# A change to a kernel

A Trainium2 kernel in raw Bass. Each change is traced through the code before it is run; then its result is given, and at the end why.

## The inputs

The reference program's inputs, by name, type and shape:

~~~text
x: float32 [64, 128, 128]
adj: float32 [64, 128, 128]
nodemask: float32 [64, 128]
L0_gnn_W: float32 [128, 128]
L0_gnn_a: float32 [4, 64]
L1_gnn_eps: float32 [1]
L1_gnn_W1: float32 [128, 256]
L1_gnn_b1: float32 [256]
L1_gnn_W2: float32 [256, 128]
L1_gnn_b2: float32 [128]
L2_gnn_weight: float32 [128, 128]
L2_gnn_bias: float32 [128]
L3_gnn_weight: float32 [5, 128, 128]
L3_gnn_w_ih: float32 [384, 128]
L3_gnn_w_hh: float32 [384, 128]
L3_gnn_b_ih: float32 [384]
L3_gnn_b_hh: float32 [384]
~~~

## The kernel

This version passes the check below. Parts that the changes do not touch are left out, as marked.

~~~python
from contextlib import ExitStack
import concourse.bass as bass
from concourse import mybir
from concourse.alu_op_type import AluOpType as ALU
ACT = mybir.ActivationFunctionType
AXIS = mybir.AxisListType
F32 = mybir.dt.float32
F16 = mybir.dt.float16
BF16 = mybir.dt.bfloat16
I32 = mybir.dt.int32
GRAPHS, NODES, DIM = 64, 128, 128
HEADS = 4
HEAD_DIM = DIM // HEADS
HIDDEN = 256
GRU_STEPS = 5
GATES = 3
GROUP = 4
GROUPS = GRAPHS // GROUP
COLS = GROUP * NODES
STREAMS = 2
PAIRS = GROUPS // STREAMS
BANKS = 4
SLOTS = STREAMS * GRU_STEPS
LOOP_FROM = 2
EPS = 1e-5
SLOPE = 0.2
MASKED = -(2.0 ** 120)
LO_ROW = 32
SCALE_EXP = 12
SCORE_EXP = 7
LEAST = 2.0 ** -60
def mm(nc, out, lhsT, rhs, start=True, stop=True):
    return nc.tensor.matmul(out, lhsT, rhs, start=start, stop=stop)
def build(nc, io):
    with ExitStack() as ctx:
        def sb(name, shape, dt=F32):
            return ctx.enter_context(nc.sbuf_tensor(name, shape, dt))
        t = {}
        t["x"] = sb("x_all", [128, GRAPHS, DIM])
        t["edges"] = sb("edges", [128, GRAPHS, NODES], F16)
        t["h0T"] = sb("h0T", [128, GRAPHS, NODES])
        t["ident"] = sb("ident", [128, 128])
        t["ident16"] = sb("ident16", [128, 128], F16)
# ... lines 44 to 55 left out
        t["gru_w"] = sb("gru_w", [128, 2, GRU_STEPS + 1, GATES * DIM], F16)
        t["gates_b"] = sb("gates_b", [128, 9])
        t["mask"] = sb("mask", [128, GRAPHS])
        psum = ctx.enter_context(nc.psum_tensor("psum", [128, STREAMS, BANKS, 512], F32))
        prologue(nc, io, t, psum)
        first_layers(nc, io, t, psum)
        gru_layer(nc, io, t, psum)
B_R, B_Z, B_NZ, B_IN, B_HN, UNSCALE, N_UNSCALE, SCALE, E_UNSCALE = range(9)
def prologue(nc, io, t, psum):
    with ExitStack() as ctx:
        def sb(name, shape, dt=F32):
            return ctx.enter_context(nc.sbuf_tensor(name, shape, dt))
        def sem(name):
            return ctx.enter_context(nc.semaphore(name))
# ... lines 70 to 89 left out
        turned = sem("weights_transposed")
# ... lines 91 to 96 left out
        P = psum[:, :, :, :].rearrange("p s b c -> p (s b) c")
# ... lines 98 to 119 left out
        @block.sync
        def _(sp):
            for out, in_ in loads:
                sp.dma_start(out, in_).then_inc(loaded, 16)
            with nc.allow_non_contiguous_dma(reason="bias vectors of 256 or 384 numbers, one per partition"):
                for out, in_ in columns:
                    sp.dma_start(out, in_).then_inc(loaded, 16)
        @block.gpsimd
        def _(pool):
            for k, eye in enumerate((t["ident"], t["ident16"], t["identb"])):
                pool.memset(eye[:, :], 0.0).then_inc(glink, 1)
                pool.wait_ge(glink, k + 1)
                pool.affine_select(out=eye[:, :], in_=eye[:, :], compare_op=ALU.not_equal, fill=1.0, base=0,
                                   pattern=[[-1, 128]], channel_multiplier=1).then_inc(made, 1)
            pool.memset(ones[:, :], 1.0).then_inc(made, 1)
            links = 3
            for pick, row in ((t["pick_i"], 0), (t["pick_j"], HEADS)):
                pool.memset(pick[:, :, :], 0.0).then_inc(glink, 1)
                links += 1
                for part in (0, LO_ROW):
                    pool.wait_ge(glink, links)
                    pool.affine_select(out=pick[:, :, :], in_=pick[:, :, :], compare_op=ALU.not_equal, fill=1.0,
                                       base=-(row + part), pattern=[[-1, HEADS], [0, 128]],
                                       channel_multiplier=1).then_inc(glink, 1)
                    links += 1
        @block.tensor
        def _(pe):
            pe.wait_ge(made, 4)
            pe.wait_ge(loaded, all_loaded)
            sources = [gw[:, l, :] for l in range(GRU_STEPS)] + [wi[:, k, :] for k in range(GATES)] + \
                      [wh[:, k, :] for k in range(GATES)]
            for k, src in enumerate(sources):
                nc.tensor.transpose(P[:, k // 4, k % 4 * 128:(k % 4 + 1) * 128], src, t["ident"][:, :])
            nc.tensor.transpose(P[:, 2, 384:384 + GRAPHS], nm[:, :], t["ident"][0:64, 0:64]).then_inc(turned, 1)
            pe.wait_ge(kept, 1)
            for l in range(GRU_STEPS):
                last = mm(nc, P[:, 3 + l, 0:GATES * DIM], gwT[:, l, :], wiT[:, :])
            last.then_inc(fused, 1)
            pe.wait_ge(maxed, 1)
            nc.tensor.transpose(P[0:1, 0, 0:128], top[:, 0:1], t["ident"][:, :])
            nc.tensor.transpose(P[0:1, 0, 128:256], top[:, 1:2], t["ident"][:, :]).then_inc(scale_step, 1)
            pe.wait_ge(maxed, 2)
            mm(nc, P[:, 1, 0:2], ones[:, :], top1[:, 0:2]).then_inc(scale_step, 1)
        @block.vector
        def _(dve):
# ... lines 165 to 182 left out
            linked(v.tensor_copy(gb[:, B_IN:B_IN + 1], bi[:, 2:3]))
            dve.wait_ge(turned, 1)
            v.tensor_copy(gwT[:, 0:4, :], P[:, 0, :].rearrange("p (l e) -> p l e", l=4))
            v.tensor_copy(gwT[:, 4, :], P[:, 1, 0:128])
# ... lines 187 to 193 left out
            v.tensor_reduce(top[:, 0:1], gf[:, :, :].rearrange("p l c -> p (l c)"), AXIS.X, ALU.max,
                            apply_absolute_value=True).then_inc(maxed, 1)
            dve.wait_ge(scale_step, 1)
            linked(v.tensor_reduce(top1[:, 2:4], P[0:1, 0, 0:256].rearrange("p (k c) -> p k c", k=2), AXIS.X, ALU.max))
            v.tensor_scalar(top1[:, 0:2], top1[:, 2:4], LEAST, None, ALU.max).then_inc(maxed, 1)
            dve.wait_ge(scale_step, 2)
            for k, (exp, scale, unscale) in enumerate(((SCALE_EXP, gb[:, SCALE:SCALE + 1], gb[:, UNSCALE:UNSCALE + 1]),
# ... lines 201 to 216 left out
def first_layers(nc, io, t, psum):
    with ExitStack() as ctx:
        def one(name, shape, dt=F32):
            return ctx.enter_context(nc.sbuf_tensor(name, shape, dt))
        def two(name, shape, dt=F32):
            return [one(f"{name}{s}", shape, dt) for s in range(2)]
        def sem(name):
            return ctx.enter_context(nc.semaphore(name))
        LAYERS = range(4)
# ... lines 226 to 249 left out
        passed = {e: sem(f"{e}_passed") for e in ("vector", "scalar", "gpsimd")}
# ... lines 251 to 282 left out
        z_psum = [sem(f"z_psum{n}") for n in range(2)]
        z_ready = [sem(f"z_ready{n}") for n in range(2)]
# ... lines 285 to 290 left out
        B_LATE, B_TURN, B_HW, B_WIDE = 4, 5, 6, 7
        P = psum[:, :, :, :].rearrange("p s b c -> p (s b) c")
        BACKS = 4
        class Group:
            def __init__(self, p, q, back):
                self.p, self.q, self.back = p, q, back
                self.number = p * 2 + (q - back)
# ... lines 298 to 314 left out
        def slots(eng, slot):
            def one_slot(p, q):
                def at(back):
                    group = Group(p, q, back)
                    return group if group.exists else None
                slot(at)
            for p in range(LOOP_FROM):
                for q in range(2):
                    one_slot(p, q)
            with eng.Fori(LOOP_FROM, GROUPS // 2) as p:
                for q in range(2):
                    one_slot(p, q)
            for q in range(BACKS - 1):
                one_slot(GROUPS // 2, q)
# ... lines 329 to 340 left out
        def _(sp):
            def load(p, first):
                for q in range(2):
                    group = Group(p, q, 0)
                    if not first:
                        sp.wait_ge(x_loaded[q], 16 * p)
                    sp.dma_start(xs(group), io["x"][group.all].rearrange("g n d -> n g d")).then_inc(x_loaded[q], 16)
                    if not first:
                        sp.wait_ge(adjT_psum, group.before(2).count)
                        sp.wait_ge(gone_ready, group.before(2).count)
                        sp.wait_ge(edges_ready, group.before(2).count)
                    sp.dma_start(adj[q][:, :, :], io["adj"][group.all].rearrange("g n m -> n g m"))\
                        .then_inc(adj_loaded[q], 16)
            load(0, True)
            with sp.Fori(1, GROUPS // 2) as p:
                load(p, False)
        @block.gpsimd
        def _(pool):
            wait_apart = apart(pool, "gpsimd")
            def add_self(group):
                pool.wait_ge(adjT_ready, group.count)
                if group.before(2).exists:
                    pool.wait_ge(z_psum[0], group.before(2).count)
                pool.tensor_tensor(adjT1[group.odd][:, :, :], adjT[group.odd][:, :, :],
                                   t["self_eye"][:, :].unsqueeze(1).to_broadcast([128, GROUP, 128]), ALU.add)\
                    .then_inc(adjT1_ready, 1)
            def bias(group, n, b):
                wait_apart(y_ready[n + 1], group.count)
                pool.tensor_tensor(xs(group), xs(group), b[:, :].unsqueeze(1).to_broadcast([128, GROUP, DIM]), ALU.add)\
                    .then_inc(biased[n], 1)
            def less_max(group, g):
                pool.wait_ge(max_done, group.graph_count(g))
                pool.tensor_tensor(prob[:, g, :, :], prob[:, g, :, :],
                                   top[:, g, :].unsqueeze(2).to_broadcast([128, HEADS, NODES]),
                                   ALU.subtract).then_inc(shifted, 1)
            def add_attended(group):
                wait_apart(att_done, group.count)
                pool.tensor_tensor(xs(group), xs(group), att[:, :, :, :].rearrange("p g h d -> p g (h d)"), ALU.add)\
                    .then_inc(x_attended, 1)
            def slot(at):
                if at(1):
                    add_self(at(1))
                if at(2):
                    bias(at(2), 1, t["b3"])
                if at(0):
                    less_max(at(0), 0)
                    less_max(at(0), 1)
                    less_max(at(0), 2)
                if at(1):
                    bias(at(1), 0, t["b2"])
                if at(0):
                    less_max(at(0), 3)
                    add_attended(at(0))
            pool.memset(eps_col[:, :], EPS).then_inc(constants, 1)
            for s in range(2):
                pool.memset(hW[s][:, :, :, HEAD_DIM:], 1.0).then_inc(constants, 1)
            pool.wait_ge(constants, 3)
            slots(pool, slot)
# ... lines 399 to 402 left out
                    last = nc.tensor.transpose(P[:, bank, g * 128:(g + 1) * 128], src[:, g, :], t["ident"][:, :])
# ... lines 404 to 438 left out
                    last = nc.tensor.transpose(P[:, g, h * 128:(h + 1) * 128], prob[:, g, h, :], t["ident"][:, :])
# ... lines 440 to 448 left out
            def neighbours(group, n, bank, near, signal):
                pe.wait_ge(y_ready[n + 1], group.count)
                pe.wait_ge(signal, group.count)
                if n == 1:
                    wait_users(pe, (h0T_kept, group.before(1)))
                for g in range(GROUP):
                    last = mm(nc, P[:, bank, g * 128:(g + 1) * 128], y[n + 1][:, g, :], near[:, g, :])
                last.then_inc(z_psum[n], 1)
# ... lines 457 to 481 left out
            def slot(at):
                if at(1):
                    turn_prob(at(1), 2)
                if at(2):
                    out_0(at(2))
                if at(0):
                    turn_y0(at(0))
                if at(1):
                    turn_prob(at(1), 3)
                    for g in range(GROUP):
                        attend(at(1), g)
                if at(0):
                    score_terms(at(0))
                if at(1):
                    turn_adj(at(1))
                if at(3):
                    turn_y3(at(3))
                if at(0):
                    scores(at(0), 0)
                    scores(at(0), 1)
                    scores(at(0), 2)
                if at(2):
                    neighbours(at(2), 1, B_LATE, adjT[at(2).odd], adjT_ready)
                if at(0):
                    scores(at(0), 3)
                    project(at(0))
                if at(2):
                    out_1(at(2))
                if at(1):
                    neighbours(at(1), 0, B_TURN, adjT1[at(1).odd], adjT1_ready)
                if at(0):
                    turn_prob(at(0), 0)
                if at(1):
                    hidden(at(1), 0, B_WIDE)
                    hidden(at(1), 1, B_TURN)
                if at(0):
                    turn_prob(at(0), 1)
            pe.wait_ge(constants, 3)
            slots(pe, slot)
        @block.scalar
        def _(act):
            a = nc.scalar
            wait_apart = apart(act, "scalar")
            def rstd_of(group, n):
                act.wait_ge(var_ready[n], group.count)
                a.activation(log_var[n][:, :], mean_var[n][:, :, 1], ACT.Ln, bias=eps_col[:, 0:1]).then_inc(log_done[n], 1)
                act.wait_ge(log_done[n], group.count)
                a.activation(rstd[n][:, :], log_var[n][:, :], ACT.Exp, scale=-0.5).then_inc(rstd_ready[n], 1)
            def normalise(group, n):
                wait_apart(shift_ready[n], group.count)
# ... lines 532 to 535 left out
            def keep_hT(group):
                act.wait_ge(yT_psum, group.count)
                if group.before(1).exists:
                    act.wait_ge(e_psum, group.before(1).count)
                    act.wait_ge(hW_psum, group.before(1).count)
                a.activation(hT[:, :], P[:, B_TURN, :], ACT.Relu).then_inc(hT_ready, 1)
            def keep_e(group):
                act.wait_ge(e_psum, group.count)
                if group.before(2).exists:
                    act.wait_ge(score_ready, group.before(2).graph_count(GROUP - 1))
                a.copy(e_parts[group.odd][:, :], P[:, B_WIDE, :]).then_inc(e_hi, 1)
            def keep_hW(group):
                act.wait_ge(hW_psum, group.count)
                if group.before(2).exists:
                    act.wait_ge(att_psum, group.before(2).count)
                a.copy(hW[group.odd][:, :, :, 0:HEAD_DIM],
                       P[:, B_HW, :].rearrange("p (g h d) -> p g h d", g=GROUP, h=HEADS)).then_inc(hW_ready, 1)
            def keep_adjT(group):
                act.wait_ge(adjT_psum, group.count)
                if group.before(2).exists:
                    act.wait_ge(z_psum[1], group.before(2).count)
                a.copy(flat(adjT[group.odd][:, :, :]), P[:, B_TURN, :]).then_inc(adjT_ready, 1)
            def slope(group, g):
                act.wait_ge(score_ready, group.graph_count(g))
                a.activation(prob[:, g, :, :].rearrange("p h m -> p (h m)"), P[:, g, :], ACT.Copy, scale=SLOPE)\
                    .then_inc(sloped, 1)
            def exponential(group, g):
                act.wait_ge(shifted, group.graph_count(g))
                a.activation(prob[:, g, :, :], prob[:, g, :, :], ACT.Exp, scale=t["gates_b"][:, E_UNSCALE:E_UNSCALE + 1])\
                    .then_inc(exp_done, 1)
            def keep_probT(group, g):
                act.wait_ge(probT_psum, group.graph_count(g))
                a.copy(probT[:, g, :, :].rearrange("p h n -> p (h n)"), P[:, g, :]).then_inc(probT_act, 1)
            def keep_z(group, n, bank):
                act.wait_ge(z_psum[n], group.count)
                a.copy(flat(zT[n][:, :, :]), P[:, bank, :]).then_inc(z_ready[n], 1)
            def keep_hidden(group, k, bank):
                act.wait_ge(hid_psum[k], group.count)
                a.activation(hid[:, k, :], P[:, bank, :], ACT.Relu, bias=t["b1"][:, k:k + 1]).then_inc(hid_ready[k], 1)
            def slot(at):
                if at(1):
                    exponential(at(1), 1)
# ... lines 578 to 619 left out
            act.preload_act_table_set("natural_log_exp_and_others")
            act.wait_ge(constants, 3)
            slots(act, slot)
        @block.vector
        def _(dve):
            v = nc.vector
            wait_apart = apart(dve, "vector")
            def moments(group, n, signal, count):
                wait_apart(signal, count)
# ... lines 629 to 655 left out
                v.tensor_scalar(t["edges"][:, group.all, :], adj[group.odd][:, :, :], 0.0, None, ALU.not_equal)\
                    .then_inc(edges_ready, 1)
            def keep_e_lo(group):
                dve.wait_ge(e_hi, group.count)
                v.tensor_tensor(e_parts[group.odd][LO_ROW:2 * LO_ROW, :], P[LO_ROW:2 * LO_ROW, B_WIDE, :],
                                e_parts[group.odd][LO_ROW:2 * LO_ROW, :], ALU.subtract).then_inc(e_lo, 1)
            def leaky(group, g):
                row = prob[:, g, :, :].rearrange("p h m -> p (h m)")
# ... lines 664 to 671 left out
            def divide(group):
# ... lines 673 to 676 left out
                v.tensor_tensor(att[:, :, :, :], sums[:, :, :, 0:HEAD_DIM],
                                rsum[:, :, :].unsqueeze(3).to_broadcast([128, GROUP, HEADS, HEAD_DIM]),
                                ALU.mult).then_inc(att_done, 1)
            def add_out(group, n, bank):
                dve.wait_ge(out_psum[n], group.count)
                dve.wait_ge(biased[n], group.count)
                v.tensor_tensor(xs(group), P[:, bank, :].rearrange("p (g d) -> p g d", g=GROUP), xs(group), ALU.add)\
                    .then_inc(x_added[n], 1)
            def keep_h0T(group):
                dve.wait_ge(h0T_psum, group.count)
                v.tensor_copy(t["h0T"][:, group.all, :], P[:, B_LATE, :].rearrange("p (g n) -> p g n", g=GROUP))\
                    .then_inc(h0T_kept, 1)
            def slot(at):
                if at(1):
                    row_max(at(1), 2)
# ... lines 692 to 734 left out
            slots(dve, slot)
def gru_layer(nc, io, t, psum):
    with ExitStack() as ctx:
        def pair(name, shape, dt=F32):
            return [ctx.enter_context(nc.sbuf_tensor(f"{name}{s}", shape, dt)) for s in range(STREAMS)]
        def sem(name):
            return ctx.enter_context(nc.semaphore(name))
        h = pair("h", [128, COLS])
        hp = pair("h_parts", [128, 2, COLS], F16)
        hn = pair("h_nodes", [128, 2, GROUP, DIM], F16)
        tp = pair("t_parts", [128, 2, COLS], F16)
        r = pair("r", [128, COLS])
        z = pair("z", [128, COLS])
        zc = pair("zc", [128, COLS])
        zh = pair("zh", [128, COLS])
        cand = pair("cand", [128, COLS])
        new = pair("new", [128, COLS])
        out = pair("out", [128, GROUP, DIM])
        hi_ready = sem("hi_ready")
        lo_ready = sem("lo_ready")
        turned = sem("turned")
        nodes_ready = sem("nodes_ready")
        t_psum = sem("t_psum")
        t_hi = sem("t_hi")
        t_lo = sem("t_lo")
        r_psum = sem("r_psum")
        z_psum = sem("z_psum_gru")
        n_psum = sem("n_psum")
        r_ready = sem("r_ready")
        z_ready = sem("z_ready_gru")
        zc_ready = sem("zc_ready")
        zh_ready = sem("zh_ready")
        gated = sem("gated")
        summed = sem("summed")
        cand_ready = sem("cand_ready")
        mixed = sem("mixed")
        h_ready = sem("h_ready")
        back_psum = sem("back_psum")
        out_ready = sem("out_ready")
        stored = [sem(f"stored{s}") for s in range(STREAMS)]
        R, Z, N, T = range(BANKS)
        LAST = SLOTS - STREAMS
        gb = t["gates_b"]
        def col(i):
            return gb[:, i:i + 1]
        def at(p, k):
            return (p - 1, k + SLOTS) if k < 0 else (p + 1, k - SLOTS) if k >= SLOTS else (p, k)
        def nth(p, k):
            return p * SLOTS + (k + 1)
        def group_nth(p, s):
            return p * STREAMS + (s + 1)
        def group(p, s):
            return bass.ds(p * (STREAMS * GROUP) + s * GROUP, GROUP)
        def by_graph(x):
            return x.rearrange("p (g n) -> p g n", g=GROUP)
        def h_in(p, k):
            return t["h0T"][:, group(p, k), :] if k < STREAMS else by_graph(h[k % 2][:, :])
        def pairs(eng, pair_of_slots):
            pair_of_slots(0, False, True)
            with eng.Fori(1, PAIRS - 1) as p:
                pair_of_slots(p, True, True)
            pair_of_slots(PAIRS - 1, True, False)
        block = ctx.enter_context(nc.Block())
        @block.tensor
        def _(pe):
            def gate(bank, which, step, parts, terms, start=False, stop=False):
                for n, (w, m) in enumerate(terms):
                    last = mm(nc, bank, t["gru_w"][:, w, step, which * DIM:(which + 1) * DIM], parts[:, m, :],
                              start and n == 0, stop and n == len(terms) - 1)
                return last
            HI, LO = [(0, 0), (1, 0)], [(0, 1)]
            def back(p, s):
                pe.wait_ge(h_ready, nth(p, LAST + s))
                for g in range(GROUP):
                    last = nc.tensor.transpose(psum[:, s, N, g * 128:(g + 1) * 128], h[s][:, g * 128:(g + 1) * 128],
                                               t["ident"][:, :])
                last.then_inc(back_psum, 1)
            def slot(p, k, before):
                s, step = k % 2, k // 2
                bank = [psum[:, s, b, :] for b in range(BANKS)]
                turn = bank[T].bitcast(F16).rearrange("p (m g c) -> p m g c", m=2, g=GROUP)
                if k < STREAMS and before:
                    back(p - 1, s)
                pe.wait_ge(hi_ready, nth(p, k))
                for g in range(GROUP):
                    nc.tensor.transpose(turn[:, 0, g, :], hp[s][:, 0, g * 128:(g + 1) * 128], t["ident16"][:, :])
                gate(bank[R], 0, GRU_STEPS, hp[s], HI, start=True)
                pe.wait_ge(lo_ready, nth(p, k))
                for g in range(GROUP):
                    last = nc.tensor.transpose(turn[:, 1, g, :], hp[s][:, 1, g * 128:(g + 1) * 128], t["ident16"][:, :])
                last.then_inc(turned, 1)
                gate(bank[R], 0, GRU_STEPS, hp[s], LO)
                gate(bank[Z], 1, GRU_STEPS, hp[s], HI + LO, start=True)
                pe.wait_ge(nodes_ready, nth(p, k))
                for g in range(GROUP):
                    for m in range(2):
                        last = mm(nc, bank[T][:, g * 128:(g + 1) * 128], hn[s][:, m, g, :],
                                  t["edges"][:, p * (STREAMS * GROUP) + (s * GROUP + g), :], m == 0, m == 1)
                last.then_inc(t_psum, 1)
                if k < STREAMS and before:
                    pe.wait_ge(out_ready, group_nth(p - 1, s))
                gate(bank[N], 2, GRU_STEPS, hp[s], HI + LO, start=True, stop=True)
                pe.wait_ge(t_hi, nth(p, k))
                gate(bank[R], 0, step, tp[s], HI)
                gate(bank[Z], 1, step, tp[s], HI[:1])
                pe.wait_ge(t_lo, nth(p, k))
                gate(bank[R], 0, step, tp[s], LO, stop=True).then_inc(r_psum, 1)
                gate(bank[Z], 1, step, tp[s], HI[1:] + LO, stop=True).then_inc(z_psum, 1)
                gate(bank[T], 2, step, tp[s], HI + LO, start=True, stop=True).then_inc(n_psum, 1)
            def pair_of_slots(p, before, after):
                for k in range(SLOTS):
                    slot(p, k, before)
            pairs(pe, pair_of_slots)
            for s in range(STREAMS):
                back(PAIRS - 1, s)
        @block.scalar
        def _(act):
            def candidate(p, k):
                act.wait_ge(summed, nth(p, k))
                nc.scalar.activation(cand[k % 2][:, :], new[k % 2][:, :], ACT.Tanh, bias=col(B_IN), scale=col(UNSCALE))\
                    .then_inc(cand_ready, 1)
            def pair_of_slots(p, before, after):
                for k in range(SLOTS):
                    s = k % 2
                    if k or before:
                        candidate(*at(p, k - 1))
                    act.wait_ge(t_psum, nth(p, k))
                    nc.scalar.copy(tp[s][:, 0, :], psum[:, s, T, :]).then_inc(t_hi, 1)
                    act.wait_ge(r_psum, nth(p, k))
                    nc.scalar.activation(r[s][:, :], psum[:, s, R, :], ACT.Sigmoid, bias=col(B_R), scale=col(UNSCALE))\
                        .then_inc(r_ready, 1)
                    act.wait_ge(z_psum, nth(p, k))
                    nc.scalar.activation(z[s][:, :], psum[:, s, Z, :], ACT.Sigmoid, bias=col(B_Z), scale=col(UNSCALE))\
                        .then_inc(z_ready, 1)
                    nc.scalar.activation(zc[s][:, :], psum[:, s, Z, :], ACT.Sigmoid, bias=col(B_NZ),
                                         scale=col(N_UNSCALE)).then_inc(zc_ready, 1)
            act.preload_act_table_set("sigmoid_and_others")
            pairs(act, pair_of_slots)
            candidate(PAIRS - 1, SLOTS - 1)
        @block.gpsimd
        def _(pool):
            with pool.Fori(0, PAIRS) as p:
                for k in range(SLOTS):
                    s = k % 2
                    pool.wait_ge(z_ready, nth(p, k))
                    pool.tensor_tensor(by_graph(zh[s][:, :]), by_graph(z[s][:, :]), h_in(p, k), ALU.mult)\
                        .then_inc(zh_ready, 1)
                    pool.wait_ge(mixed, nth(p, k))
                    pool.wait_ge(zh_ready, nth(p, k))
                    pool.tensor_tensor(h[s][:, :], cand[s][:, :], zh[s][:, :], ALU.add).then_inc(h_ready, 1)
        @block.vector
        def _(dve):
            v = nc.vector
            def split_hi(p, k):
                hi = hp[k % 2][:, 0, :]
                if k < STREAMS:
                    v.tensor_copy(by_graph(hi), h_in(p, k)).then_inc(hi_ready, 1)
                else:
                    dve.wait_ge(mixed, nth(p, k - STREAMS))
                    dve.wait_ge(zh_ready, nth(p, k - STREAMS))
                    v.tensor_tensor(hi, cand[k % 2][:, :], zh[k % 2][:, :], ALU.add).then_inc(hi_ready, 1)
            def split_lo(p, k):
                if k >= STREAMS:
                    dve.wait_ge(h_ready, nth(p, k - STREAMS))
                dve.wait_ge(hi_ready, nth(p, k))
                v.tensor_tensor(by_graph(hp[k % 2][:, 1, :]), h_in(p, k), by_graph(hp[k % 2][:, 0, :]), ALU.subtract)\
                    .then_inc(lo_ready, 1)
            def add_input(p, k):
                s = k % 2
                dve.wait_ge(gated, nth(p, k))
                dve.wait_ge(n_psum, nth(p, k))
                v.tensor_tensor(new[s][:, :], psum[:, s, T, :], r[s][:, :], ALU.add).then_inc(summed, 1)
            def mix(p, k):
                s = k % 2
                dve.wait_ge(cand_ready, nth(p, k))
                dve.wait_ge(zc_ready, nth(p, k))
                v.tensor_tensor(cand[s][:, :], cand[s][:, :], zc[s][:, :], ALU.mult).then_inc(mixed, 1)
            def finish(p, s):
                dve.wait_ge(back_psum, group_nth(p, s))
                dve.wait_ge(stored[s], 16 * p + 16)
                for g in range(GROUP):
                    graph = p * (STREAMS * GROUP) + (s * GROUP + g)
                    last = v.scalar_tensor_tensor(out[s][:, g, :], psum[:, s, N, g * 128:(g + 1) * 128],
                                                  t["mask"][:, bass.ds(graph, 1)], t["x"][:, graph, :],
                                                  ALU.mult, ALU.add)
                last.then_inc(out_ready, 1)
            def pair_of_slots(p, before, after):
                for k in range(SLOTS):
                    s = k % 2
                    tail = k > 0 or before
                    if tail:
                        add_input(*at(p, k - 1))
                    dve.wait_ge(turned, nth(p, k))
                    v.tensor_copy(hn[s][:, :, :, :].rearrange("p m g c -> p (m g c)"), psum[:, s, T, :].bitcast(F16))\
                        .then_inc(nodes_ready, 1)
                    if k < STREAMS and before:
                        finish(p - 1, s)
                    if tail:
                        mix(*at(p, k - 1))
                    dve.wait_ge(t_hi, nth(p, k))
                    v.tensor_tensor(tp[s][:, 1, :], psum[:, s, T, :], tp[s][:, 0, :], ALU.subtract).then_inc(t_lo, 1)
                    if k + 1 < SLOTS or after:
                        split_hi(*at(p, k + 1))
                        split_lo(*at(p, k + 1))
                    dve.wait_ge(r_ready, nth(p, k))
                    v.scalar_tensor_tensor(r[s][:, :], psum[:, s, N, :], col(B_HN), r[s][:, :], ALU.add, ALU.mult)\
                        .then_inc(gated, 1)
            for s in range(STREAMS):
                dve.sem_inc(stored[s], 16)
            split_hi(0, 0)
            split_lo(0, 0)
            pairs(dve, pair_of_slots)
            add_input(PAIRS - 1, SLOTS - 1)
            mix(PAIRS - 1, SLOTS - 1)
            for s in range(STREAMS):
                finish(PAIRS - 1, s)
        @block.sync
        def _(sp):
            with sp.Fori(0, PAIRS) as p:
                for s in range(STREAMS):
                    sp.wait_ge(out_ready, group_nth(p, s))
                    sp.dma_start(io["out"][group(p, s)].rearrange("g n d -> n g d"), out[s][:, :, :])\
                        .then_inc(stored[s], 16)
            for s in range(STREAMS):
                sp.wait_ge(stored[s], 16 * PAIRS + 16)
NAMES = ["x", "adj", "nodemask", "L0_gnn_W", "L0_gnn_a", "L1_gnn_eps", "L1_gnn_W1", "L1_gnn_b1", "L1_gnn_W2",
         "L1_gnn_b2", "L2_gnn_weight", "L2_gnn_bias", "L3_gnn_weight", "L3_gnn_w_ih", "L3_gnn_w_hh", "L3_gnn_b_ih",
         "L3_gnn_b_hh"]
def kernel(**inputs):
# ... lines 964 to 968 left out
    for name in NAMES:
        a = np.ascontiguousarray(inputs[name])
        arrays[f"in_{name}"] = a
        io[name] = nc.dram_tensor(f"in_{name}", a.shape, mybir.dt.from_np(a.dtype), kind="ExternalInput").ap()
    io["out"] = nc.dram_tensor("out_x", (GRAPHS, NODES, DIM), F32, kind="ExternalOutput").ap()
# ... lines 974 to 977 left out
~~~

## The check

Each version is built for the chip and then run in the instruction-level simulator with its race detector on. The run must end, and the outputs must be finite and agree with the reference within bounds. A version can fail by a data race, a semaphore race, a deadlock, NaN or inf, wrong values, a read of memory that it has not written, or a refusal by the build. The simulator fills memory that was never written with NaN and refuses most reads of bytes that still belong to an earlier tile.

## Change 1, to the kernel above

~~~diff
--- before.py
+++ after.py
@@ -17,8 +17,8 @@
 GROUP = 4
 GROUPS = GRAPHS // GROUP
 COLS = GROUP * NODES
-STREAMS = 2
-PAIRS = GROUPS // STREAMS
+STREAMS = 4
+ROUNDS = GROUPS // STREAMS
 BANKS = 4
 SLOTS = STREAMS * GRU_STEPS
 LOOP_FROM = 2
@@ -56,7 +56,7 @@
         t["gru_w"] = sb("gru_w", [128, 2, GRU_STEPS + 1, GATES * DIM], F16)
         t["gates_b"] = sb("gates_b", [128, 9])
         t["mask"] = sb("mask", [128, GRAPHS])
-        psum = ctx.enter_context(nc.psum_tensor("psum", [128, STREAMS, BANKS, 512], F32))
+        psum = ctx.enter_context(nc.psum_tensor("psum", [128, 2, BANKS, 512], F32))
         prologue(nc, io, t, psum)
         first_layers(nc, io, t, psum)
         gru_layer(nc, io, t, psum)
@@ -735,21 +735,20 @@
             slots(dve, slot)
 def gru_layer(nc, io, t, psum):
     with ExitStack() as ctx:
-        def pair(name, shape, dt=F32):
+        def each(name, shape, dt=F32):
             return [ctx.enter_context(nc.sbuf_tensor(f"{name}{s}", shape, dt)) for s in range(STREAMS)]
         def sem(name):
             return ctx.enter_context(nc.semaphore(name))
-        h = pair("h", [128, COLS])
-        hp = pair("h_parts", [128, 2, COLS], F16)
-        hn = pair("h_nodes", [128, 2, GROUP, DIM], F16)
-        tp = pair("t_parts", [128, 2, COLS], F16)
-        r = pair("r", [128, COLS])
-        z = pair("z", [128, COLS])
-        zc = pair("zc", [128, COLS])
-        zh = pair("zh", [128, COLS])
-        cand = pair("cand", [128, COLS])
-        new = pair("new", [128, COLS])
-        out = pair("out", [128, GROUP, DIM])
+        hp = each("h_parts", [128, 2, COLS], F16)
+        hn = each("h_nodes", [128, 2, GROUP, DIM], F16)
+        tp = each("t_parts", [128, 2, COLS], F16)
+        r = each("r", [128, COLS])
+        z = each("z", [128, COLS])
+        zc = each("zc", [128, COLS])
+        zh = each("zh", [128, COLS])
+        cand = each("cand", [128, COLS])
+        new = each("new", [128, COLS])
+        out = each("out", [128, GROUP, DIM])
         hi_ready = sem("hi_ready")
         lo_ready = sem("lo_ready")
         turned = sem("turned")
@@ -759,6 +758,7 @@
         t_lo = sem("t_lo")
         r_psum = sem("r_psum")
         z_psum = sem("z_psum_gru")
+        h_share = sem("h_share")
         n_psum = sem("n_psum")
         r_ready = sem("r_ready")
         z_ready = sem("z_ready_gru")
@@ -769,194 +769,215 @@
         cand_ready = sem("cand_ready")
         mixed = sem("mixed")
         h_ready = sem("h_ready")
+        passed = sem("gpsimd_passed_gru")
         back_psum = sem("back_psum")
         out_ready = sem("out_ready")
         stored = [sem(f"stored{s}") for s in range(STREAMS)]
         R, Z, N, T = range(BANKS)
-        LAST = SLOTS - STREAMS
         gb = t["gates_b"]
         def col(i):
             return gb[:, i:i + 1]
-        def at(p, k):
-            return (p - 1, k + SLOTS) if k < 0 else (p + 1, k - SLOTS) if k >= SLOTS else (p, k)
-        def nth(p, k):
-            return p * SLOTS + (k + 1)
-        def group_nth(p, s):
+        class Slot:
+            def __init__(self, p, i, s, back):
+                self.now = (p, i, s)
+                self.count = p * SLOTS + i * STREAMS + (s - back + 1)
+                self.exists = not (isinstance(p, int) and isinstance(i, int)) or 0 < self.count <= SLOTS * ROUNDS
+                if s < back:
+                    s += STREAMS
+                    if isinstance(i, int) and i == 0:
+                        p, i = p - 1, GRU_STEPS
+                    i = i - 1
+                self.p, self.step, self.s = p, i, s - back
+                self.bank = [psum[:, self.s % 2, b, :] for b in range(BANKS)]
+                self.graph = p * (STREAMS * GROUP) + self.s * GROUP
+        def group_count(p, s):
             return p * STREAMS + (s + 1)
         def group(p, s):
             return bass.ds(p * (STREAMS * GROUP) + s * GROUP, GROUP)
+        def state(slot):
+            return t["h0T"][:, group(slot.p, slot.s), :]
         def by_graph(x):
             return x.rearrange("p (g n) -> p g n", g=GROUP)
-        def h_in(p, k):
-            return t["h0T"][:, group(p, k), :] if k < STREAMS else by_graph(h[k % 2][:, :])
-        def pairs(eng, pair_of_slots):
-            pair_of_slots(0, False, True)
-            with eng.Fori(1, PAIRS - 1) as p:
-                pair_of_slots(p, True, True)
-            pair_of_slots(PAIRS - 1, True, False)
+        def slots(eng, slot):
+            def one_slot(p, i, s, ended):
+                def at(back):
+                    found = Slot(p, i, s, back)
+                    return found if found.exists else None
+                slot(at, s, ended)
+            def later_steps(p):
+                with eng.Fori(1, GRU_STEPS) as i:
+                    for s in range(STREAMS):
+                        one_slot(p, i, s, None)
+            for s in range(STREAMS):
+                one_slot(0, 0, s, None)
+            later_steps(0)
+            with eng.Fori(1, ROUNDS) as p:
+                for s in range(STREAMS):
+                    one_slot(p, 0, s, p - 1)
+                later_steps(p)
+            for s in range(STREAMS):
+                one_slot(ROUNDS, 0, s, ROUNDS - 1)
         block = ctx.enter_context(nc.Block())
         @block.tensor
         def _(pe):
-            def gate(bank, which, step, parts, terms, start=False, stop=False):
-                for n, (w, m) in enumerate(terms):
+            def gate(bank, which, step, parts, start=False, stop=False):
+                for n, (w, m) in enumerate([(0, 0), (1, 0), (0, 1)]):
                     last = mm(nc, bank, t["gru_w"][:, w, step, which * DIM:(which + 1) * DIM], parts[:, m, :],
-                              start and n == 0, stop and n == len(terms) - 1)
+                              start and n == 0, stop and n == 2)
                 return last
-            HI, LO = [(0, 0), (1, 0)], [(0, 1)]
+            def turn_parts(now, two_before):
+                turn = now.bank[T].bitcast(F16).rearrange("p (m g c) -> p m g c", m=2, g=GROUP)
+                if two_before:
+                    pe.wait_ge(summed, two_before.count)
+                pe.wait_ge(hi_ready, now.count)
+                for m in range(2):
+                    if m == 1:
+                        pe.wait_ge(lo_ready, now.count)
+                    for g in range(GROUP):
+                        last = nc.tensor.transpose(turn[:, m, g, :], hp[now.s][:, m, g * 128:(g + 1) * 128],
+                                                   t["ident16"][:, :])
+                last.then_inc(turned, 1)
+            def neighbours(now):
+                pe.wait_ge(nodes_ready, now.count)
+                for g in range(GROUP):
+                    for m in range(2):
+                        last = mm(nc, now.bank[T][:, g * 128:(g + 1) * 128], hn[now.s][:, m, g, :],
+                                  t["edges"][:, now.graph + g, :], m == 0, m == 1)
+                last.then_inc(t_psum, 1)
             def back(p, s):
-                pe.wait_ge(h_ready, nth(p, LAST + s))
-                for g in range(GROUP):
-                    last = nc.tensor.transpose(psum[:, s, N, g * 128:(g + 1) * 128], h[s][:, g * 128:(g + 1) * 128],
+                pe.wait_ge(h_ready, STREAMS + p * SLOTS + (SLOTS - STREAMS + s + 1))
+                pe.wait_ge(gated, p * SLOTS + (SLOTS + s - 2 + 1))
+                for g in range(GROUP):
+                    last = nc.tensor.transpose(psum[:, s % 2, N, g * 128:(g + 1) * 128],
+                                               t["h0T"][:, p * (STREAMS * GROUP) + (s * GROUP + g), :],
                                                t["ident"][:, :])
                 last.then_inc(back_psum, 1)
-            def slot(p, k, before):
-                s, step = k % 2, k // 2
-                bank = [psum[:, s, b, :] for b in range(BANKS)]
-                turn = bank[T].bitcast(F16).rearrange("p (m g c) -> p m g c", m=2, g=GROUP)
-                if k < STREAMS and before:
-                    back(p - 1, s)
-                pe.wait_ge(hi_ready, nth(p, k))
-                for g in range(GROUP):
-                    nc.tensor.transpose(turn[:, 0, g, :], hp[s][:, 0, g * 128:(g + 1) * 128], t["ident16"][:, :])
-                gate(bank[R], 0, GRU_STEPS, hp[s], HI, start=True)
-                pe.wait_ge(lo_ready, nth(p, k))
-                for g in range(GROUP):
-                    last = nc.tensor.transpose(turn[:, 1, g, :], hp[s][:, 1, g * 128:(g + 1) * 128], t["ident16"][:, :])
-                last.then_inc(turned, 1)
-                gate(bank[R], 0, GRU_STEPS, hp[s], LO)
-                gate(bank[Z], 1, GRU_STEPS, hp[s], HI + LO, start=True)
-                pe.wait_ge(nodes_ready, nth(p, k))
-                for g in range(GROUP):
-                    for m in range(2):
-                        last = mm(nc, bank[T][:, g * 128:(g + 1) * 128], hn[s][:, m, g, :],
-                                  t["edges"][:, p * (STREAMS * GROUP) + (s * GROUP + g), :], m == 0, m == 1)
-                last.then_inc(t_psum, 1)
-                if k < STREAMS and before:
-                    pe.wait_ge(out_ready, group_nth(p - 1, s))
-                gate(bank[N], 2, GRU_STEPS, hp[s], HI + LO, start=True, stop=True)
-                pe.wait_ge(t_hi, nth(p, k))
-                gate(bank[R], 0, step, tp[s], HI)
-                gate(bank[Z], 1, step, tp[s], HI[:1])
-                pe.wait_ge(t_lo, nth(p, k))
-                gate(bank[R], 0, step, tp[s], LO, stop=True).then_inc(r_psum, 1)
-                gate(bank[Z], 1, step, tp[s], HI[1:] + LO, stop=True).then_inc(z_psum, 1)
-                gate(bank[T], 2, step, tp[s], HI + LO, start=True, stop=True).then_inc(n_psum, 1)
-            def pair_of_slots(p, before, after):
-                for k in range(SLOTS):
-                    slot(p, k, before)
-            pairs(pe, pair_of_slots)
-            for s in range(STREAMS):
-                back(PAIRS - 1, s)
+            def slot(at, s, ended):
+                two_before = at(2)
+                if at(0):
+                    turn_parts(at(0), two_before)
+                if at(1):
+                    pe.wait_ge(t_lo, at(1).count)
+                    gate(at(1).bank[R], 0, at(1).step, tp[at(1).s], stop=True).then_inc(r_psum, 1)
+                    gate(at(1).bank[T], 2, at(1).step, tp[at(1).s], start=True, stop=True).then_inc(n_psum, 1)
+                if ended is not None:
+                    if s == 2 and not at(0):
+                        pe.wait_ge(out_ready, group_count(ended, 0))
+                    if s == 3 and not at(0):
+                        pe.wait_ge(out_ready, group_count(ended, 1))
+                    back(ended, s)
+                if at(0):
+                    if two_before:
+                        pe.wait_ge(zc_ready, two_before.count)
+                    gate(at(0).bank[Z], 1, GRU_STEPS, hp[s], start=True)
+                    neighbours(at(0))
+                if at(1):
+                    gate(at(1).bank[Z], 1, at(1).step, tp[at(1).s], stop=True).then_inc(z_psum, 1)
+                if at(0):
+                    if two_before:
+                        pe.wait_ge(r_ready, two_before.count)
+                    gate(at(0).bank[R], 0, GRU_STEPS, hp[s], start=True)
+                    if ended is not None:
+                        pe.wait_ge(out_ready, group_count(ended, s))
+                    gate(at(0).bank[N], 2, GRU_STEPS, hp[s], start=True, stop=True).then_inc(h_share, 1)
+            slots(pe, slot)
         @block.scalar
         def _(act):
-            def candidate(p, k):
-                act.wait_ge(summed, nth(p, k))
-                nc.scalar.activation(cand[k % 2][:, :], new[k % 2][:, :], ACT.Tanh, bias=col(B_IN), scale=col(UNSCALE))\
-                    .then_inc(cand_ready, 1)
-            def pair_of_slots(p, before, after):
-                for k in range(SLOTS):
-                    s = k % 2
-                    if k or before:
-                        candidate(*at(p, k - 1))
-                    act.wait_ge(t_psum, nth(p, k))
-                    nc.scalar.copy(tp[s][:, 0, :], psum[:, s, T, :]).then_inc(t_hi, 1)
-                    act.wait_ge(r_psum, nth(p, k))
-                    nc.scalar.activation(r[s][:, :], psum[:, s, R, :], ACT.Sigmoid, bias=col(B_R), scale=col(UNSCALE))\
+            a = nc.scalar
+            def slot(at, s, ended):
+                if at(0):
+                    act.wait_ge(t_psum, at(0).count)
+                    a.copy(tp[s][:, 0, :], at(0).bank[T]).then_inc(t_hi, 1)
+                if at(1):
+                    one = at(1)
+                    act.wait_ge(z_psum, one.count)
+                    a.activation(z[one.s][:, :], one.bank[Z], ACT.Sigmoid, bias=col(B_Z), scale=col(UNSCALE))\
+                        .then_inc(z_ready, 1)
+                    a.activation(zc[one.s][:, :], one.bank[Z], ACT.Sigmoid, bias=col(B_NZ), scale=col(N_UNSCALE))\
+                        .then_inc(zc_ready, 1)
+                    act.wait_ge(summed, one.count)
+                    a.activation(cand[one.s][:, :], new[one.s][:, :], ACT.Tanh, bias=col(B_IN), scale=col(UNSCALE))\
+                        .then_inc(cand_ready, 1)
+                if at(0):
+                    act.wait_ge(r_psum, at(0).count)
+                    a.activation(r[s][:, :], at(0).bank[R], ACT.Sigmoid, bias=col(B_R), scale=col(UNSCALE))\
                         .then_inc(r_ready, 1)
-                    act.wait_ge(z_psum, nth(p, k))
-                    nc.scalar.activation(z[s][:, :], psum[:, s, Z, :], ACT.Sigmoid, bias=col(B_Z), scale=col(UNSCALE))\
-                        .then_inc(z_ready, 1)
-                    nc.scalar.activation(zc[s][:, :], psum[:, s, Z, :], ACT.Sigmoid, bias=col(B_NZ),
-                                         scale=col(N_UNSCALE)).then_inc(zc_ready, 1)
             act.preload_act_table_set("sigmoid_and_others")
-            pairs(act, pair_of_slots)
-            candidate(PAIRS - 1, SLOTS - 1)
+            slots(act, slot)
         @block.gpsimd
         def _(pool):
-            with pool.Fori(0, PAIRS) as p:
-                for k in range(SLOTS):
-                    s = k % 2
-                    pool.wait_ge(z_ready, nth(p, k))
-                    pool.tensor_tensor(by_graph(zh[s][:, :]), by_graph(z[s][:, :]), h_in(p, k), ALU.mult)\
+            def slot(at, s, ended):
+                if at(0):
+                    now = at(0)
+                    pool.wait_ge(z_ready, now.count)
+                    pool.sem_inc(passed, 1)
+                    pool.tensor_tensor(by_graph(zh[s][:, :]), by_graph(z[s][:, :]), state(now), ALU.mult)\
                         .then_inc(zh_ready, 1)
-                    pool.wait_ge(mixed, nth(p, k))
-                    pool.wait_ge(zh_ready, nth(p, k))
-                    pool.tensor_tensor(h[s][:, :], cand[s][:, :], zh[s][:, :], ALU.add).then_inc(h_ready, 1)
+                    pool.wait_ge(mixed, now.count)
+                    pool.wait_ge(zh_ready, now.count)
+                    pool.sem_inc(passed, 1)
+                    pool.tensor_tensor(state(now), by_graph(cand[s][:, :]), by_graph(zh[s][:, :]), ALU.add)\
+                        .then_inc(h_ready, 1)
+            pool.sem_inc(h_ready, STREAMS)
+            slots(pool, slot)
         @block.vector
         def _(dve):
             v = nc.vector
-            def split_hi(p, k):
-                hi = hp[k % 2][:, 0, :]
-                if k < STREAMS:
-                    v.tensor_copy(by_graph(hi), h_in(p, k)).then_inc(hi_ready, 1)
-                else:
-                    dve.wait_ge(mixed, nth(p, k - STREAMS))
-                    dve.wait_ge(zh_ready, nth(p, k - STREAMS))
-                    v.tensor_tensor(hi, cand[k % 2][:, :], zh[k % 2][:, :], ALU.add).then_inc(hi_ready, 1)
-            def split_lo(p, k):
-                if k >= STREAMS:
-                    dve.wait_ge(h_ready, nth(p, k - STREAMS))
-                dve.wait_ge(hi_ready, nth(p, k))
-                v.tensor_tensor(by_graph(hp[k % 2][:, 1, :]), h_in(p, k), by_graph(hp[k % 2][:, 0, :]), ALU.subtract)\
-                    .then_inc(lo_ready, 1)
-            def add_input(p, k):
-                s = k % 2
-                dve.wait_ge(gated, nth(p, k))
-                dve.wait_ge(n_psum, nth(p, k))
-                v.tensor_tensor(new[s][:, :], psum[:, s, T, :], r[s][:, :], ALU.add).then_inc(summed, 1)
-            def mix(p, k):
-                s = k % 2
-                dve.wait_ge(cand_ready, nth(p, k))
-                dve.wait_ge(zc_ready, nth(p, k))
-                v.tensor_tensor(cand[s][:, :], cand[s][:, :], zc[s][:, :], ALU.mult).then_inc(mixed, 1)
             def finish(p, s):
-                dve.wait_ge(back_psum, group_nth(p, s))
+                dve.wait_ge(back_psum, group_count(p, s))
                 dve.wait_ge(stored[s], 16 * p + 16)
                 for g in range(GROUP):
                     graph = p * (STREAMS * GROUP) + (s * GROUP + g)
-                    last = v.scalar_tensor_tensor(out[s][:, g, :], psum[:, s, N, g * 128:(g + 1) * 128],
+                    last = v.scalar_tensor_tensor(out[s][:, g, :], psum[:, s % 2, N, g * 128:(g + 1) * 128],
                                                   t["mask"][:, bass.ds(graph, 1)], t["x"][:, graph, :],
                                                   ALU.mult, ALU.add)
                 last.then_inc(out_ready, 1)
-            def pair_of_slots(p, before, after):
-                for k in range(SLOTS):
-                    s = k % 2
-                    tail = k > 0 or before
-                    if tail:
-                        add_input(*at(p, k - 1))
-                    dve.wait_ge(turned, nth(p, k))
-                    v.tensor_copy(hn[s][:, :, :, :].rearrange("p m g c -> p (m g c)"), psum[:, s, T, :].bitcast(F16))\
+            def slot(at, s, ended):
+                if at(0):
+                    dve.wait_ge(h_ready, at(0).count)
+                    v.tensor_copy(by_graph(hp[s][:, 0, :]), state(at(0))).then_inc(hi_ready, 1)
+                if at(2):
+                    two = at(2)
+                    dve.wait_ge(gated, two.count)
+                    dve.wait_ge(n_psum, two.count)
+                    v.tensor_tensor(new[two.s][:, :], two.bank[T], r[two.s][:, :], ALU.add).then_inc(summed, 1)
+                if at(0):
+                    dve.wait_ge(hi_ready, at(0).count)
+                    v.tensor_tensor(by_graph(hp[s][:, 1, :]), state(at(0)), by_graph(hp[s][:, 0, :]), ALU.subtract)\
+                        .then_inc(lo_ready, 1)
+                if at(1):
+                    one = at(1)
+                    dve.wait_ge(t_hi, one.count)
+                    v.tensor_tensor(tp[one.s][:, 1, :], one.bank[T], tp[one.s][:, 0, :], ALU.subtract).then_inc(t_lo, 1)
+                if at(0):
+                    dve.wait_ge(turned, at(0).count)
+                    v.tensor_copy(hn[s][:, :, :, :].rearrange("p m g c -> p (m g c)"), at(0).bank[T].bitcast(F16))\
                         .then_inc(nodes_ready, 1)
-                    if k < STREAMS and before:
-                        finish(p - 1, s)
-                    if tail:
-                        mix(*at(p, k - 1))
-                    dve.wait_ge(t_hi, nth(p, k))
-                    v.tensor_tensor(tp[s][:, 1, :], psum[:, s, T, :], tp[s][:, 0, :], ALU.subtract).then_inc(t_lo, 1)
-                    if k + 1 < SLOTS or after:
-                        split_hi(*at(p, k + 1))
-                        split_lo(*at(p, k + 1))
-                    dve.wait_ge(r_ready, nth(p, k))
-                    v.scalar_tensor_tensor(r[s][:, :], psum[:, s, N, :], col(B_HN), r[s][:, :], ALU.add, ALU.mult)\
+                if at(2):
+                    two = at(2)
+                    dve.wait_ge(cand_ready, two.count)
+                    dve.wait_ge(zc_ready, two.count)
+                    v.tensor_tensor(cand[two.s][:, :], cand[two.s][:, :], zc[two.s][:, :], ALU.mult).then_inc(mixed, 1)
+                if ended is not None:
+                    finish(ended, s)
+                if at(1):
+                    one = at(1)
+                    dve.wait_ge(r_ready, one.count)
+                    dve.wait_ge(h_share, one.count)
+                    v.scalar_tensor_tensor(r[one.s][:, :], one.bank[N], col(B_HN), r[one.s][:, :], ALU.add, ALU.mult)\
                         .then_inc(gated, 1)
             for s in range(STREAMS):
                 dve.sem_inc(stored[s], 16)
-            split_hi(0, 0)
-            split_lo(0, 0)
-            pairs(dve, pair_of_slots)
-            add_input(PAIRS - 1, SLOTS - 1)
-            mix(PAIRS - 1, SLOTS - 1)
-            for s in range(STREAMS):
-                finish(PAIRS - 1, s)
+            slots(dve, slot)
         @block.sync
         def _(sp):
-            with sp.Fori(0, PAIRS) as p:
+            with sp.Fori(0, ROUNDS) as p:
                 for s in range(STREAMS):
-                    sp.wait_ge(out_ready, group_nth(p, s))
+                    sp.wait_ge(out_ready, group_count(p, s))
                     sp.dma_start(io["out"][group(p, s)].rearrange("g n d -> n g d"), out[s][:, :, :])\
                         .then_inc(stored[s], 16)
             for s in range(STREAMS):
-                sp.wait_ge(stored[s], 16 * PAIRS + 16)
+                sp.wait_ge(stored[s], 16 * ROUNDS + 16)
 NAMES = ["x", "adj", "nodemask", "L0_gnn_W", "L0_gnn_a", "L1_gnn_eps", "L1_gnn_W1", "L1_gnn_b1", "L1_gnn_W2",
          "L1_gnn_b2", "L2_gnn_weight", "L2_gnn_bias", "L3_gnn_weight", "L3_gnn_w_ih", "L3_gnn_w_hh", "L3_gnn_b_ih",
          "L3_gnn_b_hh"]
~~~

### Trace

1. Hunks in order.
 - Constants: `STREAMS = 4`, `ROUNDS = 16 / 4 = 4`, `SLOTS = 4 * 5 = 20`, so there are 80 slots in all.
 - `psum` is pinned to `[128, 2, BANKS, 512]`, with the same bytes as before.
 - `pair` becomes `each` with four copies; `h` is dropped, and the state lives in `t["h0T"]`.
 - New semaphores are `h_share` and `passed`.
 - Helper `Slot` replaces `nth`/`at`, and `slots` replaces `pairs`, with nested Fori.
 - PE: `turn_parts`, `neighbours`, `back` and `slot` are reordered over `at(0)`, `at(1)`, `at(2)`, with banks by `s % 2`.
 - DVE is skewed over the same lags, ACT over `at(0)` and `at(1)`, and Pool uses only `at(0)`. Pool adds 4 to `h_ready` at the start and writes the state in place.
 - SP loops over `ROUNDS`.

2. Space. The GRU tiles become ten names of 2 KiB times four, 80 KiB, against 44 KiB before. The printed persistent ones are x 32, edges 16, h0T 32 and gru_w 9 KiB, with small identities. Some allocations in lines 44 to 55 are left out, so no total is formed. Printed parts reach about 170 KiB against the roughly 208 KiB that the Trainium skill's SBUF page gives. Nothing here points to an overflow.

3. Does `Slot` index correctly? The count is `p*20 + i*4 + (s-back+1)`.
 - (0,0,0) back 1 gives count 0, absent. (0,0,1) back 2 gives 0, absent.
 - In a loop trip i=1, s=0, back=1: s becomes 4, i becomes 0, stream 3, count 4. Correct.
 - At p=1, i=0, s=0, back=2: p=0, i=4, stream 2, count 19. Correct.
 - At (4,0,s), back 0 gives 81 to 84, all absent. Back 1 gives 80 at s=0 and is absent from s=1. Back 2 gives 79 and 80 at s=0 and s=1, then is absent.
 The decoding holds for all three lags.

4. Can `h_ready` be met? Call a slot n, with count n+1. DVE waits `h_ready >= n+1`. Pool starts with 4 and adds one per slot, so that value means slot n-4 is done, for steps 1 to 4 the same group one step before. The first four waits pass on the initial 4. The update in place, `state(now)`, follows `mixed(n)`, which DVE issues after waiting for `turned(n)`. That needs `lo_ready(n)`, so both of DVE's state reads are finished. Closed by `pool.wait_ge(mixed, now.count)`, and for Pool's own read by `pool.wait_ge(zh_ready, now.count)`.

5. PSUM, shared by slots n and n-2.
 - T: `turn_parts` waits `summed(n-2)`, the last read, which itself follows `n_psum`, `t_lo` and `t_hi`.
 - Z: `pe.wait_ge(zc_ready, two_before.count)` precedes the new start.
 - R: `pe.wait_ge(r_ready, two_before.count)` does the same.
 - N: DVE reads it for `gated(n-2)`, and `summed(n-2)` follows `dve.wait_ge(gated, two.count)`, already awaited by PE.
 Do the R and Z groups survive the interleaving? Slot n-1 uses the other set, so a start in slot n clears different banks. Accumulation is intact.

6. SBUF reuse after four slots.
 - `hp`: DVE waited for `h_share(n-4)`, PE's last read of it, before rewriting.
 - `hn`: `t_psum(n-4)` lies behind `t_hi`.
 - `tp`: ACT awaited `z_psum(n-4)`, and DVE is ordered through the later chain.
 - `r`: ACT awaited `summed(n-4)`.
 - `z`, `zc`, `cand`, `zh`: behind `h_ready` for n-4, reached through `hi_ready(n)`.
 - `new`: DVE awaited `cand_ready(n-4)` in its mix.
 Each has an ordering edge.

7. Does a middle slot progress, say n=10? DVE hi(10) needs Pool 6, whose mix is in DVE slot 8. Then summed(8) needs gated(8), from DVE slot 9, and n_psum(8), from PE slot 9. PE turns 10. DVE t_lo(9) needs t_hi(9), issued first in ACT slot 9. PE produces r_psum(9), then Z(10) after zc(8), which ACT slot 9 issues before its tanh. Mix(8) needs cand(8), which needs summed(8). Finally gated(9) needs r_ready(9) and h_share(9), both available. No cycle.

8. Round ends. At p=1, s=0, `back(0, 0)` waits `h_ready >= 4+17 = 21` and `gated >= 20-2+1 = 19`. Slot index 20 minus 2 is index 18, count 19, incremented in DVE slot 19. For s=2 the wait is `gated >= 21`, slot index 20, which exists because round 1 has begun. DVE increments it at its slot 21. DVE's `finish` needs `back_psum`, and PE's later N write waits `out_ready`. Rounds 0 to 2 go through.

9. The last drain, p=ROUNDS=4, ended=3. The wait is `pe.wait_ge(gated, p * SLOTS + (SLOTS + s - 2 + 1))` with p=3.
 - s=0: 60+19 = 79.
 - s=1: 80.
 - s=2: 81.
 - s=3: 82.
 How high does `gated` go? Its only increment is in DVE's `if at(1):` branch, one per existing predecessor. In the drain, `at(1)` exists only for s=0 (count 80), by the bound `0 < self.count <= SLOTS * ROUNDS`. There is no initial `sem_inc` on `gated`. So it ends at 80.

10. Is the wait at s=2 avoided by some branch? `if ended is not None:` is true with 3. The two `if s == 2 and not at(0)` and `if s == 3 and not at(0)` lines only add waits on `out_ready` (13 and 14), which are met, and then `back(ended, s)` runs unconditionally. In it, `h_ready >= 4+60+19 = 83` is met by 84. The next line asks for 81 and never gets it. PE stops. DVE then sits in `finish(3, 2)` on `back_psum >= 15`, and SP waits for `out_ready >= 15`.

11. Remaining places. `passed` is incremented by Pool and never awaited, harmless. `stored[s]` starts at 16, and round p waits for `16*p+16`, satisfied. The transpose in `back` reads fp32 SBUF into PSUM fp32, legal. ACT's extra drain slots find nothing to do.

12. Weighing. The hang is certain on every schedule, since 81 exceeds the 80 increments. No race or illegal operand was found before it. Lines left out lie outside `gru_layer` and cannot increment this `gated`. The forecast is a hang in the final drain at `back(3, 2)`.

Verdict before the run: it deadlocks (chance of passing: 3 in 100).

### Result

The version was refused by the build.

~~~text
AssertionError: a register-held lhsT / LDWEIGHTS address is not supported with float32 operands
  line 816, in slots: one_slot(p, 0, s, p - 1)
  line 806, in one_slot: slot(at, s, ended)
  line 868, in slot: back(ended, s)
  line 851, in back: last = nc.tensor.transpose(psum[:, s % 2, N, g * 128:(g + 1) * 128],
~~~

## Trying a fix

The build refuses a float32 stationary operand whose address is in a register. Line 816 passes `ended` as `p - 1` inside `eng.Fori(1, ROUNDS)`; through lines 806 and 868 it reaches `back`, where line 851 transposes `t["h0T"]` indexed by that value. The change brought this in by dropping the static tiles `h`. The repair here gives `transpose` a fixed address. `new[s]` is free: DVE has awaited `cand_ready` for its last tanh, and its next write comes after `finish` has awaited `back_psum`. DVE can therefore copy the finished state there, with a semaphore for PE. Steps 9 and 10 also hold: in the drain `back` asks `gated` for 81 and 82 of 80. A wait on `two_before.count`, where that slot exists, asks at most 80.

~~~diff
--- before.py
+++ after.py
@@ -771,4 +771,5 @@
         h_ready = sem("h_ready")
         passed = sem("gpsimd_passed_gru")
+        last_kept = sem("last_kept")
         back_psum = sem("back_psum")
         out_ready = sem("out_ready")
@@ -846,9 +847,8 @@
                 last.then_inc(t_psum, 1)
             def back(p, s):
-                pe.wait_ge(h_ready, STREAMS + p * SLOTS + (SLOTS - STREAMS + s + 1))
-                pe.wait_ge(gated, p * SLOTS + (SLOTS + s - 2 + 1))
+                pe.wait_ge(last_kept, group_count(p, s))
                 for g in range(GROUP):
                     last = nc.tensor.transpose(psum[:, s % 2, N, g * 128:(g + 1) * 128],
-                                               t["h0T"][:, p * (STREAMS * GROUP) + (s * GROUP + g), :],
+                                               new[s][:, g * 128:(g + 1) * 128],
                                                t["ident"][:, :])
                 last.then_inc(back_psum, 1)
@@ -866,4 +866,6 @@
                     if s == 3 and not at(0):
                         pe.wait_ge(out_ready, group_count(ended, 1))
+                    if two_before:
+                        pe.wait_ge(gated, two_before.count)
                     back(ended, s)
                 if at(0):
@@ -937,4 +939,7 @@
                     dve.wait_ge(h_ready, at(0).count)
                     v.tensor_copy(by_graph(hp[s][:, 0, :]), state(at(0))).then_inc(hi_ready, 1)
+                if ended is not None:
+                    dve.wait_ge(h_ready, ended * SLOTS + (SLOTS + s + 1))
+                    v.tensor_copy(by_graph(new[s][:, :]), t["h0T"][:, group(ended, s), :]).then_inc(last_kept, 1)
                 if at(2):
                     two = at(2)
~~~

Line 851 now takes a fixed address, as the old `h[s]` did, and the float16 weights with a register step were already built before line 816. `last_kept` reaches 16, `h_ready` 84 and `gated` 80, which the waits match. No SBUF is added. In the drain, bank N for streams 2 and 3 is guarded by `out_ready`. The remaining risks are a refusal or race later in the build or run, or registers on DVE. Chance of passing: 80 in 100.

The patched version passed the check.

The run confirms that the build accepts the static operand and that the drain ends; it was not run on a chip. The fixed operand and the changed `gated` wait rode in one try, so neither is proven alone. The patch cures the fault for the check. It gives up part of keeping the state only in `t["h0T"]`: each group's finished state is copied once into `new[s]`, which adds a DVE instruction before `back`. A separate tile per stream, filled by ACT, is another place for the copy.

## Why change 1 failed

A PE transpose computes `in.T @ identity` (the Trainium skill's TensorE page), so its input takes the lhsT place. That a float32 lhsT may not have a register-held address comes from the message. Before the change, `h[s][:, g * 128:(g + 1) * 128]` was indexed by Python integers. `neighbours` does use a register-held index, but on `t["edges"]`, which is F16 and stands in the rhs place.

On a chip. The build refuses this version, so no program exists and nothing reaches a chip.

The trace in hindsight. Step 11 fell short: "The transpose in `back` reads fp32 SBUF into PSUM fp32, legal." It tested dtype and memory and never asked which operand place the input fills or whether its address is fixed. The diff showed `slots` passing `p - 1` from a Fori. The refusal itself is a rule of the build that could not be derived from the printed kernel.

The last sentence of step 11 holds only for s=1 to s=3 of the drain: at s=0 `at(1)` exists with count 80, and ACT still issues both sigmoids of Z and the tanh for it. The forecast of step 12 and the verdict missed: a refusal by the build precedes any run.

The hang of steps 9 and 10 recounts correctly, but no run shows it, since the build stopped first and the patched version no longer has that wait. There, at s=2 of the drain, `at(0)` is absent, so PE waits `out_ready` for `group_count(3, 0)`, which is 13; `two_before` is absent too, so it skips `gated`.

To carry over. When a change moves a float32 matmul or transpose input from a per-stream tile to a tensor indexed by a Fori variable, check whether that input is the lhsT operand and whether its address has become register-held.
